# A change to a kernel

A Trainium2 kernel in raw Bass. Each change is traced through the code before it is run; then its result is given, and at the end why.

## The inputs

From the reference program:

~~~python
kernel_name = 'mk_metaformer_d2_conv_nchw256_r4_a02302'
~~~

The reference program's inputs, by name, type and shape:

~~~text
x: float32 [16, 64, 16, 16]
L0_conv_ca_w1: float32 [4, 64]
L0_conv_ca_b1: float32 [4]
L0_conv_ca_w2: float32 [64, 4]
L0_conv_ca_b2: float32 [64]
L0_conv_sa_w: float32 [1, 64, 3, 3]
L0_conv_sa_b: float32 [1]
L0_conv_tp_w1: float32 [4, 64]
L0_conv_tp_b1: float32 [4]
L0_conv_tp_w2: float32 [1, 4]
L0_conv_tp_b2: float32 [1]
L0_ffn_router_w: float32 [8, 64]
L0_ffn_w1: float32 [8, 64, 64]
L0_ffn_b1: float32 [8, 64]
L0_ffn_w2: float32 [8, 64, 64]
L0_ffn_b2: float32 [8, 64]
L1_conv_Wq: float32 [128, 64]
L1_conv_bq: float32 [128]
L1_conv_Wk: float32 [16, 64]
L1_conv_bk: float32 [16]
L1_conv_Wv: float32 [16, 64]
L1_conv_bv: float32 [16]
L1_conv_Wo: float32 [64, 128]
L1_conv_bo: float32 [64]
L1_ffn_Wr: float32 [64, 8]
L1_ffn_br: float32 [8]
L1_ffn_W1: float32 [8, 64, 64]
L1_ffn_b1: float32 [8, 64]
L1_ffn_g1: float32 [8, 64]
L1_ffn_be1: float32 [8, 64]
L1_ffn_m1: float32 [8, 64]
L1_ffn_v1: float32 [8, 64]
L1_ffn_W2: float32 [8, 64, 64]
L1_ffn_b2: float32 [8, 64]
L1_ffn_g2: float32 [8, 64]
L1_ffn_be2: float32 [8, 64]
L1_ffn_m2: float32 [8, 64]
L1_ffn_v2: float32 [8, 64]
L1_ffn_Wo: float32 [8, 64, 64]
L1_ffn_bo: float32 [8, 64]
~~~

## The kernel

This version passes the check below. Parts that the changes do not touch are left out, as marked.

~~~python
from contextlib import ExitStack
import numpy as np
import concourse.bass as bass
from concourse import mybir
F32 = mybir.dt.float32
F32R = mybir.dt.float32r
F16 = mybir.dt.float16
BF16 = mybir.dt.bfloat16
ALU = mybir.AluOpType
ACT = mybir.ActivationFunctionType
AX_X = mybir.AxisListType.X
P = 128
C = 64
B, H, W = 16, 16, 16
N = H * W
HALVES = 2
BH = B // HALVES
COLS = BH * N
Q = 512
NQ = COLS // Q
# ... lines 21 to 23 left out
E = 8
PAIRS = E // 2
HEADS, KD = 8, 16
# ... lines 27 to 34 left out
POS = np.float32(QUANT) * np.float32(C * N - 1)
# ... lines 36 to 38 left out
RANK = C * N - LOW
assert C * N < 4 ** 2 * RANK
# ... lines 41 to 53 left out
STEPS = NQ * PAIRS
# ... lines 55 to 58 left out
def weight_columns():
    return [
        ("center", P), ("mean", P), ("eps", 4), ("tap_th", 40), ("tp_b1", 1), ("tp_w2", P), ("tp_b2", 1),
# ... lines 62 to 68 left out
        ("f_wr", E), ("f_w1", PAIRS * P), ("f_w2", PAIRS * P), ("f_wo", PAIRS * C), ("f_bo", P), ("f_br", E),
# ... lines 70 to 77 left out
def metaformer_kernel(nc, x_dram, weights_dram, out_dram):
    ctx = ExitStack()
    with ctx:
# ... lines 81 to 85 left out
        def w(name, rows=slice(0, P), cols=None):
            a, b = AT[name]
            if cols is not None:
                a, b = a + cols.start, a + cols.stop
            return WT[rows, a:b]
        X = sb("x_resid", [P, COLS])
        HID = sb("hidden_of_all_tokens", [P, BH * COLS])
        QX, QT, SW, REL, AB, SQ, XC, RS = (HID[:, i * COLS:(i + 1) * COLS] for i in range(BH))
# ... lines 94 to 96 left out
        TH = sb("threshold_hidden", [P, 2, Q])
# ... lines 98 to 123 left out
        at = sb("count_at", [P, 4])
# ... lines 125 to 132 left out
        less = XC[:, 0:KEPT * GROUP * KEPT].rearrange("p (i j) -> p i j", i=KEPT)
        LESS = [XC[:, at:at + BH * 4 * n].bitcast(BF16).rearrange("p (b l t) -> p b l t", b=BH, l=8) for at, n in zip((0, 512), SAMPLES)]
# ... lines 135 to 139 left out
        both = sb("order_statistics", [P, 2])
# ... lines 141 to 154 left out
        TILES = B * N // P
# ... lines 156 to 170 left out
        EK = REL[:, 0:Q]
        V = AB[:, 0:Q]
        KT = AB[:, Q:2 * Q]
        MB = AB[:, 1024:2048].rearrange("p (h b c) -> p h b c", h=HALVES, b=BH)
        BD = QX[:, 0:2 * Q].rearrange("p (b n) -> p b n", n=C)
        head_mask4 = sb("head_mask_of_4", [P, C])
        QB = HS
        QS = G
# ... lines 179 to 200 left out
        c2_rows = sb("bn_shift2_rows", [P, PAIRS, E])
        W2S = sb("f_w2_scaled", [P, PAIRS * C])
        f_bias = sb("f_bias", [E, P])
        f_logits = sb("f_logits", [P, 2, E])
        fl_rows = sb("f_logits_rows", [E, N])
        f_max = sb("f_max", [P, 2])
        f_sum = sb("f_sum", [P, 2])
        fT = sb("f_weights_rows", [E, N])
        f_rest = sb("f_weights_rest", [P, 2, E])
        f_parts = sb("f_weights_parts", [P, 2, PARTS * E], BF16)
        fT3 = sb("f_weights_parts_rows", [PARTS * E, N], BF16)
        FW = SW.rearrange("p (e n) -> p e n", e=E)
        FB = REL[:, 0:N]
        HW = HS
        def h1_tile(t):
            return (QX, QT, AB, SQ)[t % H1_TILES // NQ][:, t % NQ * Q:(t % NQ + 1) * Q]
        PS = ctx.enter_context(nc.psum_tensor("ps", [P, 8, Q], F32))
        w_in, w2_in, late_in = sem("weights_in"), sem("weights2_in"), sem("late_weights_in")
        x_in = [sem(f"x_in{q}") for q in range(NQ)]
        xc_ready, xc_copied, sq_ready, var_ready = sem("xc_ready"), sem("xc_copied"), sem("sq_ready"), sem("var_ready")
# ... lines 221 to 240 left out
        ct_ready, ct_out, x_added = sem("ct_ready"), sem("ct_out"), sem("x_added")
        z_ready, gelu_done, cb_ready = sem("z_ready"), sem("gelu_done"), sem("cb_ready")
        hs_ready, w2_done = sem("hs_ready"), sem("w2_done")
        y_taken, top_used = sem("y_taken"), sem("top_used")
# ... lines 245 to 248 left out
        q_ready, q_copied, qmax_ready, qsub_ready = (sem(n) for n in ("q_ready", "q_copied", "qmax_ready", "qsub_ready"))
# ... lines 250 to 256 left out
        diag_ready, a2_ready, wo_in, parts_in, rows_zeroed = sem("diag_ready"), sem("a2_ready"), sem("wo_in"), sem("parts_in"), sem("rows_zeroed")
        c2_ready, c2_out = sem("c2_ready"), sem("c2_out")
        part_ready, t3_ready, t3_out, fw_dve, fw_act = (sem(n) for n in ("part_ready", "t3_ready", "t3_out", "fw_dve", "fw_act"))
        w2s_ready, fbias_ready, fbias_out = sem("w2s_ready"), sem("fbias_ready"), sem("fbias_out")
# ... lines 261 to 265 left out
        def cols(q, n=Q):
            return slice(q * n, (q + 1) * n)
# ... lines 268 to 270 left out
            return ap.rearrange("p (b y x) -> p b y x", b=2, x=PITCH)[:, :, 0:H, 0:W]
        def to_search_layout(b):
            g = b * HALVES * GROUP
            return QT[g:g + HALVES * GROUP, :].rearrange("j (c n) -> j c n", c=C // GROUP), AB[:, b * N:(b + 1) * N]
        class Chain:
            def __init__(self, eng, s):
                self.eng, self.s, self.n = eng, s, 0
            def __call__(self, ins):
                self.n += 1
                ins.then_inc(self.s, 1)
            def wait(self):
# ... lines 282 to 288 stand in the diff
            return 3 if n == 3 else 2 + q % 2
# ... lines 290 to 295 stand in the diff
                pe.wait_ge(ln_taken, 4 * n + q - (n < 3))
            pe.matmul(PS[:, var_bank(n, q)], w("mean"), SQ[:, cols(q)], start=True, stop=True).then_inc(var_ready, 1)
        def ln_pool_square(pool, n, q):
            pool.wait_ge(xc_copied, 4 * n + q + 1)
            pool.tensor_tensor(SQ[:, cols(q)], XC[:, cols(q)], XC[:, cols(q)], ALU.mult).then_inc(sq_ready, 1)
        def ln_act_rstd(act, n, q, eps_col):
            act.wait_ge(var_ready, 4 * n + q + 1)
            if n:
                act.wait_ge(t_ready, 4 * n)
            act.activation(RS[:, cols(q)], PS[:, var_bank(n, q)], ACT.Ln, bias=w("eps", cols=slice(eps_col, eps_col + 1))).then_inc(ln_taken, 1)
            act.wait_ge(ln_taken, 4 * n + q + 1)
            act.activation(RS[:, cols(q)], RS[:, cols(q)], ACT.Exp, scale=-0.5).then_inc(rs_ready, 1)
        def ln_dve_copy(dve, n, q):
            dve.wait_ge(xc_ready, 4 * n + q + 1)
            if n:
                dve.wait_ge(t_ready, 4 * n)
            dve.tensor_copy(XC[:, cols(q)], PS[:, center_bank(n, q)]).then_inc(xc_copied, 1)
        def ln_dve_scale(dve, n, q, t_free=None):
            dve.wait_ge(rs_ready, 4 * n + q + 1)
            dve.wait_ge(xc_copied, 4 * n + q + 1)
            if t_free:
                t_free(q)
            dve.tensor_tensor(T[:, cols(q)], XC[:, cols(q)], RS[:, cols(q)], ALU.mult).then_inc(t_ready, 1)
        def ln_dve(dve, n, t_free=None):
            for q in range(NQ + 3):
                if q < NQ:
                    ln_dve_copy(dve, n, q)
                if q >= 3:
                    ln_dve_scale(dve, n, q - 3, t_free)
        def ln_act(act, n, eps_col):
            for q in range(NQ):
                ln_act_rstd(act, n, q, eps_col)
        def pair(name, p, n=P, rows=slice(0, P)):
            return w(name, rows, slice(p * n, (p + 1) * n))
        LO, HI = slice(0, C), slice(C, P)
        def keep_clock(pe, ap, bank, n):
            for _ in range(n):
                pe.matmul(PS[:, bank, 0:N], ap[:, 0:P], ap[:, 0:N], start=True, stop=True)
# ... lines 334 to 351 left out
        def _(sp):
            x_v = x_dram.rearrange("(h b) c y x -> h c b (y x)", h=HALVES)
            sp.dma_start(WT[:, 0:FIRST], weights_dram[:, 0:FIRST]).then_inc(w_in, 16)
            for q in range(NQ):
                sp.dma_start(X[0:C, cols(q)].rearrange("c (b n) -> c b n", n=N), x_v[0, :, 2 * q:2 * q + 2]).then_inc(x_in[q], 16)
            sp.dma_start(WT[:, FIRST:EARLY], weights_dram[:, FIRST:EARLY]).then_inc(w2_in, 16)
            a, b = AT["f_wo"]
            for own, other in ((LO, HI), (HI, LO)):
                sp.dma_start(wo_other[own, :], weights_dram[other, a:b]).then_inc(wo_in, 16)
# ... lines 361 to 375 left out
            for h in range(HALVES):
                for k in range(PARTS):
                    at = C * h + E * k
                    sp.dma_start(rows32[at:at + E, 0:E * C], weights_dram[0:E, a:a + E * C]).then_inc(parts_in, 16)
                    sp.dma_start(rows32[at:at + E, E * C + h * C:E * C + (h + 1) * C],
# ... lines 381 to 400 left out
            for u in range(NQ):
                sp.wait_ge(x4_ready, 2 * u + 2)
                for h in range(HALVES):
                    sp.dma_start(o_v[h, :, 2 * u:2 * u + 2], X[h * C:(h + 1) * C, cols(u)].rearrange("c (b n) -> c b n", n=N)).then_inc(out_done, 16)
            sp.wait_ge(out_done, 16 * HALVES * NQ)
        @block.tensor
        def _(pe):
            pe.wait_ge(warm_ready, 1)
            keep_clock(pe, XC, 7, 3)
            pe.wait_ge(w_in, 16)
            for q in range(3):
                ln_pe_center(pe, 0, q, lambda q: pe.wait_ge(x_in[q], 32))
            ln_pe_var(pe, 0, 0)
            ln_pe_center(pe, 0, 3, lambda q: pe.wait_ge(x_in[q], 32))
            for q in range(1, NQ):
                ln_pe_var(pe, 0, q)
            pe.wait_ge(w2_in, 16)
            pe.wait_ge(split_set, 4)
            pe.wait_ge(xc_copied, NQ)
# ... lines 420 to 422 left out
            def sample_count(n):
                pe.wait_ge(sample_set, n + 1)
                lhs, rhs, at = ((half_b, sampled, 256), (to_layout, sampled2, 320))[n]
                pe.matmul(PS[:, 2, at:at + (64, 72)[n]], lhs[:, :], rhs[:, :], start=True, stop=True).then_inc(sample_sum, 1)
# ... lines 427 to 431 left out
            def channel_hidden(_):
# ... lines 433 to 436 left out
            def channel_weights(_):
                pe.wait_ge(ca1_out, 2)
                pe.matmul(PS[:, 3, 72:72 + BH], w("ca_w2", slice(0, 8)), ca_h[:, :], start=True, stop=True).then_inc(ca_ready, 1)
            def relative_thresholds():
                pe.wait_ge(th_out, 2)
                pe.wait_ge(xc_copied, NQ)
# ... lines 443 to 463 left out
            def center_input(q):
                pe.wait_ge(*((taps_out, 2), (taps_out, 4), (rel_out, 1), (rel_out, 2))[q])
                pe.matmul(PS[:, center_bank(1, q)], w("center"), X[:, cols(q)], start=True, stop=False, skip_group_check=True)
# ... lines 467 to 512 left out
            def route(q):
# ... lines 514 to 516 left out
                for j in range(4 * q, 4 * q + 4):
                    for h, rows in enumerate((LO, HI)):
# ... lines 519 to 521 left out
            for q in range(NQ):
                pe.wait_ge(gated_ready, q + 1)
                pe.matmul(PS[:, center_bank(1, q)], w("center"), U[:, cols(q)], start=False, stop=True, skip_group_check=True).then_inc(xc_ready, 1)
            for q in range(NQ - 1):
                ln_pe_var(pe, 1, q)
            route(0)
            ln_pe_var(pe, 1, NQ - 1)
            def moe_up(s):
# ... lines 530 to 532 left out
                if s >= 2:
                    pe.wait_ge(gelu_done, 2 * (s - 1))
                for h, rows in enumerate((LO, HI)):
                    z = tile_of(2 * s + h, Z_BANK)
                    for e, out in ((2 * p, LO), (2 * p + 1, HI)):
                        last = pe.matmul(z[out], pair("w1", e, C, rows), T[rows, cols(u)], start=True, stop=True)
# ... lines 539 to 541 left out
            def moe_share(s):
# ... lines 543 to 547 left out
                for h, rows in enumerate((LO, HI)):
# ... lines 549 to 552 left out
                    for e, out in enumerate((LO, HI)):
# ... lines 554 to 566 left out
            def moe_bias(u):
                if u:
                    pe.wait_ge(y_taken, (0, 1, 1, 2)[u])
                if u == 2:
                    pe.wait_ge(gelu_done, 2 * STEPS - 3)
                for k in range(PARTS):
                    for h, out in enumerate((LO, HI)):
                        pe.matmul(PS[out, Y_BANK[u]], B2[:, k, cols(h, C)], CT[:, cols(u)], start=k == 0, stop=False)
            def moe_down(s):
# ... lines 576 to 579 left out
                for h, out in enumerate((LO, HI)):
                    last = pe.matmul(PS[out, Y_BANK[u]], pair("w2", p, C), HID[:, cols(2 * s + h)], start=False, stop=p == PAIRS - 1)
                if p == PAIRS - 1:
                    last.then_inc(w2_done, 1)
            pe.wait_ge(xc_copied, 2 * NQ)
# ... lines 585 to 588 left out
            moe_up(2)
            route(3)
            moe_up(3)
            moe_up(4)
            moe_turn(0)
            moe_up(5)
            moe_share(0)
            moe_up(6)
            moe_up(7)
            for s in range(STEPS):
                if s + AHEAD < STEPS:
# ... lines 600 to 618 stand in the diff
                    pe.matmul(PS[:, query_bank(2 * u + h)].rearrange("p (k c) -> p k c", c=P), ones16[rows, :], BQ[rows, :].unsqueeze(1).to_broadcast([C, 4, P]),
                              start=True, stop=False, skip_group_check=True)
                for k in range(4):
                    for h, rows in enumerate((LO, HI)):
                        last = pe.matmul(PS[:, query_bank(2 * u + h), cols(k, P)], T[rows, cols(4 * u + k, P)], w("wq", rows, cols(h, P)),
                                         start=False, stop=True, skip_group_check=True)
                last.then_inc(q_ready, 1)
            def queries_back(i):
                pe.wait_ge(qn_ready, i + 1)
                pe.wait_ge(*((qs_ready, i - 1) if i >= 2 else (q_copied, 3 + i)))
                for k in range(4):
                    last = pe.transpose(PS[:, 4 + i % 2, cols(k, P)], QB[:, i % 4, cols(k, P)], w("ident"))
                last.then_inc(qt_ready, 1)
            def attend(u):
                pe.wait_ge(qs_ready, 2 * u + 2)
# ... lines 634 to 647 stand in the diff
                    j = b % 4
                    last = pe.matmul(PS[32 * j:32 * j + 32, 6 + b // 4, 0:N], w("wkv", cols=slice(0, 32)), T[:, cols(b, N)], start=True, stop=True)
                if q % 2:
                    last.then_inc(k_ready, 1)
                if q == 2:
                    queries(1)
            pe.wait_ge(ln_taken, 3 * NQ)
# ... lines 655 to 666 stand in the diff
                    last = pe.transpose(PS[:, 6 + g, cols(jj, P)], EK[:, cols(2 * g + jj, P)], w("ident"))
# ... lines 668 to 674 stand in the diff
                g, j = b // 4, b % 4
                for jj in range(2):
                    last = pe.matmul(PS[0:32, 2, cols(b, 32)], V[:, cols(2 * b + jj, 32)], KT[:, cols(4 * (2 * g + jj) + j, 32)], start=jj == 0, stop=jj == 1)
            last.then_inc(cx_ready, 1)
            queries_back(0)
            pe.wait_ge(cx_out, 1)
            for h in range(HALVES):
                last = pe.matmul(PS[:, 3, cols(h, P)], w("to_heads", slice(0, 32), cols(h, P)),
# ... lines 683 to 689 stand in the diff
                    for rows in (LO, HI):
                        last = pe.matmul(PS[rows, 6 + h, cols(b, C)], BD[rows, h * BH + b], w("wo", rows), start=True, stop=True)
                last.then_inc(mb_ready, 1)
            def f_route(q):
                pe.wait_ge(t_ready, 3 * NQ + q + 1)
                for b in (2 * q, 2 * q + 1):
                    last = pe.matmul(PS[0:E, 4, 0:N], w("f_wr"), T[:, cols(b, N)], start=b == 0, stop=b == BH - 1)
                return last
            def center3(u):
                if u == 1:
                    pe.wait_ge(xc_copied, 3 * NQ + 1)
                ln_pe_center(pe, 3, u, lambda q: pe.wait_ge(x3_ready, q + 1))
# ... lines 702 to 719 stand in the diff
                    pe.wait_ge(t_ready, 3 * NQ + u + 1)
                for h, rows in enumerate((LO, HI)):
                    if 2 * s + h >= 3:
                        pe.wait_ge(h1_ready, 2 * s + h - 2)
                    z = tile_of(2 * s + h, Z1_BANK)
# ... lines 725 to 731 stand in the diff
            center3(3)
            pe.wait_ge(q_copied, BH)
            pe.wait_ge(xc_copied, 3 * NQ + 2)
            ln_pe_var(pe, 3, 2)
            f_up(0)
            ln_pe_var(pe, 3, 3)
            f_route(0)
            f_route(1)
            f_up(1)
            f_route(2)
            f_route(3).then_inc(fl_ready, 1)
# ... lines 743 to 747 left out
            def f_mid(s):
# ... lines 749 to 755 left out
                pe.matmul(za[LO], w2[LO], ha[LO], start=True, stop=True)
                pe.matmul(zc[HI], w2[HI], ha[HI], start=True, stop=True)
                pe.matmul(za[HI], w2[LO], hc[LO], start=True, stop=True)
                pe.matmul(zc[LO], w2[HI], hc[HI], start=True, stop=True).then_inc(z2_ready, 1)
            def f_down(s):
# ... lines 761 to 767 left out
                pe.matmul(y1[LO], pair("f_wo", p, C, LO), HW[LO, a], start=first, stop=final)
                pe.matmul(y2[HI], wo_other[HI, cols(p, C)], HW[HI, a], start=first, stop=final)
                pe.matmul(y1[HI], wo_other[LO, cols(p, C)], HW[LO, c], start=first, stop=final)
                pe.matmul(y2[LO], pair("f_wo", p, C, HI), HW[HI, c], start=first, stop=final).then_inc(wo_done, 1)
# ... lines 772 to 780 left out
            def f_weights_spread(g):
                if g >= 2:
                    pe.wait_ge((fw_dve, fw_act)[g % 2], 1)
                for e in (2 * g, 2 * g + 1):
                    last = pe.matmul(PS[:, Y2_BANK[g % 2], cols(e % 2, N)], SEL[0:PARTS * E, e * C:e * C + 1].to_broadcast([PARTS * E, P]), fT3[:, :],
                                     start=True, stop=True)
                last.then_inc(fb_ready, 1)
            def f_bias_spread():
                pe.wait_ge(ft_out, 1)
                pe.matmul(PS[:, Z2_BANK[2], 0:N], f_bias[:, :], fT[:, :], start=True, stop=True).then_inc(fb_ready, 1)
            pe.wait_ge(ln_taken, 4 * NQ)
            pe.wait_ge(xc_copied, 4 * NQ)
# ... lines 793 to 803 left out
            for s in range(STEPS):
                if s + UPS_AHEAD < STEPS:
                    f_up(s + UPS_AHEAD)
                if s + 1 < STEPS:
# ... lines 808 to 815 left out
        def _(act):
            x_v = x_dram.rearrange("(h b) c y x -> h c b (y x)", h=HALVES)
            for q in range(NQ):
                act.dma_start(X[C:P, cols(q)].rearrange("c (b n) -> c b n", n=N), x_v[1, :, 2 * q:2 * q + 2]).then_inc(x_in[q], 16)
# ... lines 820 to 842 left out
            def channel_hidden(_):
                act.wait_ge(ca_ready, 2)
                act.activation(ca_h[:, :], PS[0:8, 3, 64:64 + BH], ACT.Relu, bias=w("ca_b1", slice(0, 8)), scale=1.0 / N).then_inc(ca1_out, 1)
            def channel_weights(_):
# ... lines 847 to 858 left out
            def full_below(n):
# ... lines 860 to 863 left out
                with nc.allow_low_precision(reason="whole numbers up to 2048"):
                    act.activation(SQ[:, 0:COLS - first], QT[:, first:COLS], ACT.Sigmoid, bias=at[:, n + 1:n + 2], scale=-1.0,
# ... lines 866 to 903 left out
            def moe_gelu(s):
                p = s % PAIRS
                act.wait_ge(z_ready, s + 1)
                for t in (2 * s, 2 * s + 1):
                    act.activation(HID[:, cols(t)], tile_of(t, Z_BANK), ACT.Gelu, bias=w("b1", cols=slice(p, p + 1))).then_inc(gelu_done, 1)
# ... lines 909 to 911 left out
            for s in range(STEPS):
# ... lines 913 to 919 left out
            for own in (LO, HI):
                for k, of in enumerate((LO, HI)):
                    act.activation(c2[own, k::HALVES], bn_c[of, PAIRS:], ACT.Copy).then_inc(c2_out, 1)
            for k, own in enumerate((LO, HI)):
                act.activation(c2_rows[own].rearrange("p g e -> p (g e)")[:, k::E + HALVES], bn_c[own, PAIRS:], ACT.Copy).then_inc(c2_ready, 1)
            act.preload_act_table_set("natural_log_exp_and_others")
            ln_act(act, 2, 0)
            def queries_out(i):
                act.wait_ge(q_ready, i // HALVES + 1)
                if i >= 4:
                    act.wait_ge(qt_ready, i - 3)
                act.activation(QB[:, i % 4], PS[:, query_bank(i)], ACT.Copy).then_inc(q_copied, 1)
            def queries_exp(i):
                act.wait_ge(qsub_ready, i + 1)
                act.activation(QB[:, i % 4], QB[:, i % 4], ACT.Exp).then_inc(qexp_ready, 1)
            def queries_store(i):
                act.wait_ge(qt_ready, i + 1)
                if i >= 4:
                    act.wait_ge(a_ready, i // HALVES - 1)
                act.activation(QS[:, i % 4], PS[:, 4 + i % 2], ACT.Copy).then_inc(qs_ready, 1)
            def keys_exp(g):
                act.wait_ge(kb_chain, 2 * g + 2)
                act.activation(EK[:, cols(g, N)], PS[:, 6 + g, 0:N], ACT.Exp, bias=kbias[:, g:g + 1], accum_out=ksum[:, g:g + 1]).then_inc(ek_exp, 1)
            def keys_out(g):
                act.wait_ge(kt_ready, g + 1)
                act.activation(KT[:, cols(g, N)], PS[:, 6 + g, 0:N], ACT.Copy).then_inc(kt_out, 1)
            def mixes_out(h):
                act.wait_ge(mb_ready, h + 1)
                act.activation(MB[:, h], PS[:, 6 + h].rearrange("p (b c) -> p b c", b=BH), ACT.Copy).then_inc(mb_out, 1)
            queries_out(0)
            keys_exp(0)
            queries_out(1)
# ... lines 952 to 986 stand in the diff
                act.wait_ge(z1_ready, s + 1)
                if s == 2:
                    act.wait_ge(a_ready, NQ)
                if 2 * s == H1_TILES - NQ:
                    act.wait_ge(var_ready, 4 * NQ)
                if 2 * s >= H1_TILES:
                    act.wait_ge(z2_ready, s - H1_TILES // 2 + 1)
                for t in (2 * s, 2 * s + 1) if only is None else (2 * s + only,):
                    act.activation(h1_tile(t), tile_of(t, Z1_BANK), ACT.Relu, bias=bn_c[:, p:p + 1], scale=bn_a[:, p:p + 1]).then_inc(h1_ready, 1)
            ln_act_rstd(act, 3, 1, 1)
# ... lines 997 to 1005 left out
            for g in (1, 3):
                act.wait_ge(fb_ready, (2, 5)[g // 2])
                act.activation(FW[:, 2 * g:2 * g + 2], PS[:, Y2_BANK[1]].rearrange("p (g n) -> p g n", g=2), ACT.Copy).then_inc(fw_act, 1)
                if g == 1:
                    act.wait_ge(fb_ready, 3)
                    act.activation(FB[:, :], PS[:, Z2_BANK[2], 0:N], ACT.Copy).then_inc(fb_out, 1)
            for s in range(3, STEPS):
                f_h1(s)
        @block.vector
        def _(dve):
            dve.memset(XC[:, 0:Q], 0.0).then_inc(warm_ready, 1)
# ... lines 1017 to 1022 left out
            for h, rows in enumerate((LO, HI)):
# ... lines 1024 to 1035 left out
            def by_level(ap, n, t):
                return ap.unsqueeze(2).to_broadcast([P, n, 8, t])
            def by_sample(ap, n, t):
                return ap.unsqueeze(3).to_broadcast([P, n, 8, t])
            AB_B = AB.rearrange("p (b n) -> p b n", b=BH)
            for first, last in ((0, 6), (6, BH)):
                n, t = last - first, SAMPLES[0]
                dve.wait_ge(abs_ready, last // 2)
                dve.tensor_tensor(LESS[0][:, first:last], by_level(AB_B[:, first:last, SAMPLE_AT[0]:SAMPLE_AT[0] + t], n, t),
                                  by_sample(ladder[:, 0].unsqueeze(1).to_broadcast([P, n, 8]), n, t), ALU.is_lt).then_inc(less_set, 1)
# ... lines 1046 to 1053 left out
            dve.scalar_tensor_tensor(ladder2[:, :, :], coarse[:, :].unsqueeze(2).to_broadcast([P, BH, 8]), LEVELS[0],
                                     ladder[:, 1].unsqueeze(1).to_broadcast([P, BH, 8]), ALU.mult, ALU.add).then_inc(ladder_set, 1)
# ... lines 1056 to 1066 left out
            dve.scalar_tensor_tensor(under2[:, 0:64].rearrange("p (b l) -> p b l", b=BH), PS[:, 2, 320:384].rearrange("p (b l) -> p b l", b=BH), QUANT * C * SAMPLES[1],
                                     w("gt_sel").unsqueeze(2).to_broadcast([P, BH, 8]), ALU.is_lt, ALU.mult).then_inc(under_set, 1)
# ... lines 1069 to 1072 left out
            for k in range(2):
                dve.tensor_scalar(at[:, k:k + 1], fine[:, :], LEVELS[1], LEVELS[1] / 2 + (2 * k - 1) * APART, ALU.mult, ALU.add).then_inc(at_set, 1)
            def full_below(n):
# ... lines 1076 to 1079 left out
                with nc.allow_low_precision(reason="whole numbers up to 2048"):
                    dve.tensor_scalar(XC[:, 0:last], QT[:, 0:last], at[:, t:t + 1], None, ALU.is_lt, ALU.add,
# ... lines 1082 to 1095 left out
            dve.tensor_scalar(at[:, 2:3], miss[:, 0:1], slope[:, 2:3], at[:, 0:1], ALU.mult, ALU.add).then_inc(at_set, 1)
# ... lines 1097 to 1102 left out
            dve.tensor_scalar(at[:, 3:4], miss[:, 1:2], slope[:, 2:3], at[:, 2:3], ALU.mult, ALU.add).then_inc(at_set, 1)
            full_below(2)
            start(dve.tensor_scalar(base[:, 2:3], slope[:, 2:3], REACH, at[:, 3:4], ALU.mult, ALU.add))
# ... lines 1106 to 1115 left out
            def count_below(n):
                dve.wait_ge(thr_ready, n)
                with nc.allow_low_precision(reason="whole numbers up to 2048"):
                    dve.tensor_scalar(XC[:, 0:DVE_COLS], QT[:, 0:DVE_COLS], thr[:, 0:1], None, ALU.is_lt, ALU.add,
# ... lines 1120 to 1123 left out
            def set_bit(n):
                dve.wait_ge(counted, n)
                dve.tensor_scalar(bit[:, :], PS[:, 0, 0:1], PS[:, 0, 1:2], C * N - RANK + 0.5, ALU.add, ALU.is_lt).then_inc(bit_ready, 1)
# ... lines 1127 to 1137 left out
            pick(dve.scalar_tensor_tensor(XC[:, :], QT[:, :], high[:, 0:1], QT[:, :], ALU.is_lt, ALU.mult))
            pick.wait()
            pick(dve.max(kept[:, :], XC[:, :]))
# ... lines 1141 to 1147 left out
            dve.tensor_tensor(spread[:, 0:GROUP * KEPT].rearrange("p (g k) -> p g k", k=KEPT), w("mask8").unsqueeze(2).to_broadcast([P, GROUP, KEPT]),
                              kept[:, :].unsqueeze(1).to_broadcast([P, GROUP, KEPT]), ALU.mult).then_inc(pick_ready, 1)
# ... lines 1150 to 1152 left out
            pick(dve.tensor_tensor(less, PS[:, 1, 0:GROUP * KEPT].unsqueeze(1).to_broadcast([P, KEPT, GROUP * KEPT]),
                                   kept[:, :].unsqueeze(2).to_broadcast([P, KEPT, GROUP * KEPT]), ALU.is_lt))
# ... lines 1155 to 1162 left out
            dve.tensor_tensor(spread2[:, :, :], w("mask8").unsqueeze(1).to_broadcast([P, 2, GROUP]),
                              picked1[:, :].unsqueeze(2).to_broadcast([P, 2, GROUP]), ALU.mult).then_inc(pick_ready, 1)
# ... lines 1165 to 1178 left out
            with dve.If(dve.value_load(fail_int[0:1, 0:1], min_val=0, max_val=P * P) > 0):
# ... lines 1180 to 1182 left out
                dve.tensor_scalar(XC[:, :], QT[:, :], thr[:, 0:1], None, ALU.is_gt).then_inc(chain_v, 1)
# ... lines 1184 to 1186 left out
                dve.tensor_tensor_reduce(out=XC[:, :], in0=XC[:, :], in1=QX[:, :], scale=1.0, scalar=0.0, op0=ALU.mult, op1=ALU.max,
# ... lines 1188 to 1195 left out
                dve.tensor_scalar(flag[:, :], PS[:, 0, 1:2], C * N - RANK + 1.5, None, ALU.is_lt).then_inc(chain_v, 1)
# ... lines 1197 to 1210 left out
            for q in range(NQ + 1):
                if q < NQ:
                    for b in (2 * q, 2 * q + 1):
                        c = cols(b, N)
# ... lines 1215 to 1222 left out
            def by_token(ap, g, n=E):
                return ap[:, cols(g, T16)].unsqueeze(2).to_broadcast([P, T16, n])
            def of(ap, g):
                return ap[:, cols(g, T16)]
            rank = w("expert_rank").unsqueeze(1).to_broadcast([P, T16, E])
# ... lines 1228 to 1292 left out
            def moe_scale(s):
                for t in (2 * s, 2 * s + 1):
                    dve.wait_ge(gelu_done, t + 1)
# ... lines 1296 to 1298 left out
            def moe_add(u):
                dve.wait_ge(w2_done, u + 1)
                dve.wait_ge(x_added, u + 1)
                dve.tensor_tensor(X[:, cols(u)], PS[:, Y_BANK[u]], X[:, cols(u)], ALU.add).then_inc(y_taken, 1)
# ... lines 1303 to 1311 left out
            route_lead(1)
            moe_scale(4)
            moe_add(0)
            moe_scale(5)
            route_shares(1)
            route_combine(1)
            moe_scale(6)
            route_parts(1)
            moe_scale(7)
            shares_out(1)
            for s in range(TURNED, STEPS):
# ... lines 1323 to 1331 stand in the diff
                dve.wait_ge(k_ready, g + 1)
                dve.reduce_max(kmax[:, g:g + 1], PS[:, 6 + g, 0:N], AX_X).then_inc(kmax_ready, 1)
                dve.wait_ge(kmax_ready, g + 1)
                dve.wait_ge(kb_in, 80)
                dve.tensor_scalar(kmax[:, g:g + 1], kmax[:, g:g + 1], kb4[:, 0:1], None, ALU.add).then_inc(kb_chain, 1)
                dve.wait_ge(kb_chain, 2 * g + 1)
                dve.tensor_scalar(kbias[:, g:g + 1], kmax[:, g:g + 1], -1.0, kb4[:, 0:1], ALU.mult, ALU.add).then_inc(kb_chain, 1)
            def keys_scale(g):
                dve.wait_ge(ek_exp, g + 1)
                dve.reciprocal(krec[:, g:g + 1], ksum[:, g:g + 1]).then_inc(krec_ready, 1)
                dve.wait_ge(krec_ready, g + 1)
                dve.tensor_scalar(EK[:, cols(g, N)], EK[:, cols(g, N)], krec[:, g:g + 1], None, ALU.mult).then_inc(ek_ready, 1)
# ... lines 1344 to 1346 left out
                dve.wait_ge(q_copied, i + 1)
                if i >= 4:
                    dve.wait_ge(qsub_ready, i - 3)
                dve.reduce_max(qmax[:, i % 4], by_head(QB[:, i % 4]), AX_X).then_inc(qmax_ready, 1)
            def queries_sum(i):
                dve.wait_ge(qexp_ready, i + 1)
                dve.tensor_reduce(qsum[:, i % 2], by_head(QB[:, i % 4]), AX_X, ALU.add).then_inc(qsum_ready, 1)
                dve.wait_ge(qsum_ready, i + 1)
                if i >= 4:
                    dve.wait_ge(qn_ready, i - 3)
                dve.reciprocal(qrec[:, i % 4], qsum[:, i % 2]).then_inc(qrec_ready, 1)
# ... lines 1358 to 1380 stand in the diff
                dve.tensor_tensor(BD[:, h * BH:(h + 1) * BH].rearrange("p b (g d) -> p b g d", d=KD),
# ... lines 1382 to 1388 stand in the diff
            queries_sum(4)
            queries_max(6)
            attn_add(0)
            queries_sum(5)
            queries_max(7)
            ln_dve_copy(dve, 3, 0)
# ... lines 1395 to 1403 stand in the diff
            ln_dve_scale(dve, 3, 1)
            ln_dve_scale(dve, 3, 2)
            ln_dve_scale(dve, 3, 3)
            f = Chain(dve, fl_chain)
            dve.wait_ge(fl_ready, 1)
            f(dve.tensor_copy(fl_rows[:, :], PS[0:E, 4, 0:N]))
            dve.wait_ge(fl_ready, 2)
            f(dve.scalar_tensor_tensor(f_logits[:, :, :], PS[:, 4, 0:2 * E].rearrange("p (t e) -> p t e", e=E), 1.0 / B,
                                       w("f_br").unsqueeze(1).to_broadcast([P, 2, E]), ALU.mult, ALU.add))
            f.wait()
            f(dve.reduce_max(f_max[:, :], f_logits[:, :, :], AX_X))
            f.wait()
            f(dve.tensor_tensor(f_logits[:, :, :], f_logits[:, :, :], f_max[:, :].unsqueeze(2).to_broadcast([P, 2, E]), ALU.subtract))
# ... lines 1417 to 1421 left out
            dve.tensor_tensor(f_logits[:, :, :], f_logits[:, :, :], f_sum[:, :].unsqueeze(2).to_broadcast([P, 2, E]), ALU.mult).then_inc(fw_ready, 1)
            def f_scale(s):
# ... lines 1424 to 1427 left out
                for t, e in ((2 * s, 2 * p), (2 * s + 1, 2 * p + 1)):
                    dve.scalar_tensor_tensor(HW[:, t % PAIRS].rearrange("p (b n) -> p b n", n=N), tile_of(t, Z2_BANK).rearrange("p (b n) -> p b n", n=N),
                                             neg_c2[:, e:e + 1], FW[:, e].unsqueeze(1).to_broadcast([P, 2, N]), ALU.max, ALU.mult).then_inc(hw_ready, 1)
            def f_add(u):
                dve.wait_ge(wo_done, PAIRS * (u + 1))
                dve.wait_ge(bias_added, 2 * u + 2)
                dve.tensor_tensor(X[:, cols(u)], PS[:, Y2_BANK[0]], X[:, cols(u)], ALU.add).then_inc(x4_ready, 1)
                dve.wait_ge(x4_ready, 2 * u + 1)
                dve.tensor_tensor(X[:, cols(u)], PS[:, Y2_BANK[1]], X[:, cols(u)], ALU.add).then_inc(x4_ready, 1)
# ... lines 1437 to 1445 left out
            dve.tensor_copy(fT3[:, :], PS[0:PARTS * E, 5].bitcast(BF16)[:, 0:N]).then_inc(t3_out, 1)
            dve.wait_ge(ft_ready, 1)
            dve.tensor_copy(fT[:, :], PS[0:E, Z2_BANK[2], 0:N]).then_inc(ft_out, 1)
# ... lines 1449 to 1453 left out
            for s in range(STEPS):
# ... lines 1455 to 1459 left out
        def _(pool):
# ... lines 1461 to 1469 left out
            for q in range(NQ):
                ln_pool_square(pool, 0, q)
                if q == 1:
                    pool.wait_ge(w2_in, 16)
                    pool.wait_ge(split_set, 1)
                    for at in (0, 64):
                        pool.tensor_copy(TAP_W[:, at:at + 32].rearrange("p (h r) -> p h r", h=HALVES)[:, :, 0:TAPS],
# ... lines 1477 to 1483 left out
            pool.tensor_copy(TAP_SUM[:, :].rearrange("p (h c) -> p h c", h=HALVES), parity[:, 4:6].unsqueeze(2).to_broadcast([P, HALVES, C])).then_inc(split_set, 1)
# ... lines 1485 to 1488 left out
            pool.tensor_tensor(half_ident[:, :], w("ident", cols=LO), w("ident", cols=HI), ALU.add)
# ... lines 1490 to 1508 left out
            for q in range(NQ):
                pool.tensor_tensor(U[:, cols(q)].rearrange("p (b n) -> p b n", n=N), T[:, cols(q)].rearrange("p (b n) -> p b n", n=N),
                                   CW[:, 2 * q:2 * q + 2].unsqueeze(2).to_broadcast([P, 2, N]), ALU.mult).then_inc(chain_g, 1)
# ... lines 1512 to 1519 left out
            for q in range(NQ):
                ln_pool_square(pool, 1, q)
# ... lines 1522 to 1525 left out
            pool.tensor_tensor(a2_diag[:, :, :], half_ident[:, :].unsqueeze(1).to_broadcast([P, PAIRS, C]),
                               bn_a[:, PAIRS:].unsqueeze(2).to_broadcast([P, PAIRS, C]), ALU.mult).then_inc(bn_chain, 1)
# ... lines 1528 to 1532 left out
            pool.tensor_tensor(head_mask4[:, :], w("head_mask", cols=LO), w("head_mask", cols=HI), ALU.add).then_inc(mask4_ready, 1)
            pool.memset(c2_rows[:, :, :], 0.0).then_inc(zeroed, 1)
            pool.wait_ge(t_ready, 2 * NQ)
            for u in range(NQ):
                pool.wait_ge(hs_ready, 2 * PAIRS * u + 1)
                for b in (2 * u, 2 * u + 1):
                    pool.tensor_tensor(X[:, cols(b, N)], X[:, cols(b, N)], U[:, cols(b, N)], ALU.add).then_inc(x1_ready, 1)
                    pool.wait_ge(x1_ready, b + 1)
                    last = pool.tensor_tensor(X[:, cols(b, N)], X[:, cols(b, N)], T[:, cols(b, N)], ALU.add)
                last.then_inc(x_added, 1)
            pool.wait_ge(c2_out, 4)
            pool.tensor_scalar(neg_c2[:, :], c2[:, :], -1.0, 0.0, ALU.mult, ALU.add).then_inc(c2_ready, 1)
            for q in range(NQ):
                ln_pool_square(pool, 2, q)
            def queries_sub(i):
                pool.wait_ge(qmax_ready, i + 1)
                q3 = QB[:, i % 4].rearrange("p (g d) -> p g d", d=KD)
                pool.tensor_tensor(q3, q3, qmax[:, i % 4].unsqueeze(2).to_broadcast([P, 32, KD]), ALU.subtract).then_inc(qsub_ready, 1)
            def queries_norm(i):
                pool.wait_ge(qrec_ready, i + 1)
                q3 = QB[:, i % 4].rearrange("p (g d) -> p g d", d=KD)
                pool.tensor_tensor(q3, q3, qrec[:, i % 4].unsqueeze(2).to_broadcast([P, 32, KD]), ALU.mult).then_inc(qn_ready, 1)
            queries_sub(0)
# ... lines 1556 to 1564 stand in the diff
            pool.wait_ge(xc_ready, 4 * NQ)
            for b in range(BH):
                pool.tensor_tensor(X[:, cols(b, N)], X[:, cols(b, N)], FB[:, :], ALU.add).then_inc(bias_added, 1)
def pack_weights(v):
    a = np.zeros((P, NCOL), np.float32)
    def put(name, rows, value, cols=slice(None)):
        lo, hi = AT[name]
        a[rows, lo:hi][:, cols] = value
    half = [slice(0, C), slice(C, P)]
    eye = np.eye(C, dtype=np.float32)
    put("eps", slice(None), np.array([1e-6, 1e-5, 1e-3, 0], np.float32))
# ... lines 1576 to 1582 left out
    for h, rows in enumerate(half):
        put("center", rows, eye - 1 / C, slice(h * C, (h + 1) * C))
# ... lines 1585 to 1604 left out
        for part, (k_w, k_b) in enumerate((("L1_conv_Wk", "L1_conv_bk"), ("L1_conv_Wv", "L1_conv_bv"))):
            at = slice((2 * part + h) * KD, (2 * part + h + 1) * KD)
            put("wkv", rows, v[k_w].T, at)
            put("kv_bias", at, v[k_b][:, None])
        put("to_heads", slice(h * KD, (h + 1) * KD), np.tile(np.eye(KD), (1, HEADS)), slice(h * P, (h + 1) * P))
        put("bo", rows, v["L1_conv_bo"][:, None])
        put("f_bo", slice(0, E), v["L1_ffn_bo"], slice(h * C, (h + 1) * C))
# ... lines 1612 to 1625 left out
        rows = half[e % 2]
        put("f_w2", rows, v["L1_ffn_W2"][e], slice(e * C, (e + 1) * C))
    put("f_wo", slice(None), v["L1_ffn_Wo"].reshape(PAIRS, P, C).transpose(1, 0, 2).reshape(P, PAIRS * C))
# ... lines 1629 to 1640 left out
~~~

## The check

Each version is built for the chip and then run in the instruction-level simulator with its race detector on. The run must end, and the outputs must be finite and agree with the reference within bounds. A version can fail by a data race, a semaphore race, a deadlock, NaN or inf, wrong values, a read of memory that it has not written, or a refusal by the build. The simulator fills memory that was never written with NaN and refuses most reads of bytes that still belong to an earlier tile.

## Change 1, to the kernel above

~~~diff
--- before.py
+++ after.py
@@ -282,7 +282,7 @@
                 self.eng.wait_ge(self.s, self.n)
         block = ctx.enter_context(nc.Block())
         def center_bank(n, q):
-            return ((0, 1, 5, 6), (4, 5, 6, 7), (0, 1, 4, 5), (2, 2, 5, 6))[n][q]
+            return ((0, 1, 5, 6), (4, 5, 6, 7), (5, 7, 0, 1), (2, 2, 5, 6))[n][q]
         def query_bank(i):
             return i % 2 + (4 if i // HALVES == 1 else 0)
         def var_bank(n, q):
@@ -290,6 +290,13 @@
         def ln_pe_center(pe, n, q, x_wait):
             x_wait(q)
             pe.matmul(PS[:, center_bank(n, q)], w("center"), X[:, cols(q)], start=True, stop=True).then_inc(xc_ready, 1)
+        def ln_pe_center_crossed(pe, q):
+            pe.wait_ge(y_taken, q + 1)
+            for b, outs in ((0, (LO, HI)), (1, (HI, LO))):
+                at = slice(q * Q + b * N, q * Q + (b + 1) * N)
+                for rows, out in zip((LO, HI), outs):
+                    last = pe.matmul(PS[out, center_bank(2, q), cols(b, N)], w("center", rows, rows), X[rows, at], start=True, stop=True)
+            last.then_inc(xc_ready, 1)
         def ln_pe_var(pe, n, q):
             pe.wait_ge(sq_ready, 4 * n + q + 1)
             if 4 * n + q >= 2:
@@ -600,19 +607,30 @@
                     moe_up(s + AHEAD)
                 if s + 1 < STEPS:
                     moe_share(s + 1)
+                if s == STEPS - 1:
+                    pe.wait_ge(gelu_done, 2 * STEPS)
+                    ln_pe_center_crossed(pe, 0)
+                    ln_pe_center_crossed(pe, 1)
                 moe_down(s)
                 if s == TURNED - 2:
                     moe_turn(1)
-            pe.wait_ge(gelu_done, 2 * STEPS)
+            ln_pe_center_crossed(pe, 2)
+            ln_pe_var(pe, 2, 0)
+            ln_pe_center_crossed(pe, 3)
             pe.wait_ge(diag_ready, 1)
             pe.matmul(PS[:, 6, 0:PAIRS * C], w("mean"), a2_diag[:, :, :].rearrange("p g c -> p (g c)"), start=True, stop=True).then_inc(a2_ready, 1)
-            for q in range(NQ):
-                ln_pe_center(pe, 2, q, lambda q: pe.wait_ge(y_taken, q + 1))
-            for q in range(NQ):
-                ln_pe_var(pe, 2, q)
+            ln_pe_var(pe, 2, 1)
+            ln_pe_var(pe, 2, 2)
+            pe.wait_ge(c2_ready, 3)
+            pe.wait_ge(wo_in, 32)
+            for p in range(PAIRS):
+                last = pe.matmul(PS[0:E, 4, 0:P].rearrange("p (d c) -> p d c", d=HALVES), c2_rows[:, p],
+                                 pair("f_wo", p, C).unsqueeze(1).to_broadcast([P, HALVES, C]), start=p == 0, stop=p == PAIRS - 1)
+            last.then_inc(fbias_ready, 1)
+            ln_pe_var(pe, 2, 3)
             def queries(u):
                 if u == 1:
-                    pe.wait_ge(xc_copied, 3 * NQ)
+                    pe.wait_ge(fbias_out, 1)
                 if u >= 2:
                     pe.wait_ge(q_copied, 4 * u - 6)
                 for h, rows in enumerate((LO, HI)):
@@ -634,14 +652,14 @@
                 if u >= 2:
                     pe.wait_ge(x3_ready, u - 1)
                 for b in range(2):
-                    for h in range(HALVES):
-                        last = pe.matmul(PS[cols(h, C), 6 + u % 2, cols(b, N)], MB[:, h, 2 * u + b], QS[:, (2 * u + h) % 4, cols(b, N)], start=True, stop=True)
+                    for h, out in enumerate(((LO, HI), (HI, LO))[b]):
+                        last = pe.matmul(PS[out, 6 + u % 2, cols(b, N)], MB[:, h, 2 * u + b], QS[:, (2 * u + h) % 4, cols(b, N)], start=True, stop=True)
                 last.then_inc(a_ready, 1)
             pe.wait_ge(bq_stacked, 16 * HALVES * PARTS)
             for q in range(NQ):
                 pe.wait_ge(t_ready, 2 * NQ + q + 1)
                 if q == 0:
-                    pe.wait_ge(xc_copied, 2 * NQ + 2)
+                    pe.wait_ge(xc_copied, 3 * NQ)
                     queries(0)
                     pe.wait_ge(w2s_ready, HALVES)
                 for b in (2 * q, 2 * q + 1):
@@ -655,12 +673,6 @@
             for t in range(16):
                 last = pe.matmul(PS[:, 3, cols(t, 32)], T[:, cols(t, P)], w("wkv", cols=slice(32, 64)), start=True, stop=True)
             last.then_inc(v_ready, 1)
-            pe.wait_ge(c2_ready, 3)
-            pe.wait_ge(wo_in, 32)
-            for p in range(PAIRS):
-                last = pe.matmul(PS[0:E, 2, 0:P].rearrange("p (d c) -> p d c", d=HALVES), c2_rows[:, p],
-                                 pair("f_wo", p, C).unsqueeze(1).to_broadcast([P, HALVES, C]), start=p == 0, stop=p == PAIRS - 1)
-            last.then_inc(fbias_ready, 1)
             def keys_turn(g):
                 pe.wait_ge(ek_ready, g + 1)
                 for jj in range(2):
@@ -668,7 +680,7 @@
                 last.then_inc(kt_ready, 1)
             keys_turn(0)
             keys_turn(1)
-            pe.wait_ge(fbias_out, 1)
+            queries(2)
             pe.wait_ge(v_out, 1)
             pe.wait_ge(kt_out, 2)
             for b in range(BH):
@@ -683,7 +695,6 @@
                                  CTX[:, :].rearrange("p (b h d) -> p h b d", b=BH, h=HALVES)[:, h], start=True, stop=True)
             last.then_inc(heads_ready, 1)
             queries_back(1)
-            queries(2)
             def mixes(h):
                 pe.wait_ge(bd_ready, h + 1)
                 for b in range(BH):
@@ -702,18 +713,19 @@
             mixes(0)
             mixes(1)
             queries_back(2)
+            queries(3)
             queries_back(3)
-            queries(3)
             pe.wait_ge(mb_out, HALVES)
             attend(0)
             queries_back(4)
             center3(0)
             queries_back(5)
             attend(1)
-            ln_pe_var(pe, 3, 0)
             queries_back(6)
+            attend(2)
             center3(1)
             queries_back(7)
+            ln_pe_var(pe, 3, 0)
             def f_up(s):
                 u, p = s // PAIRS, s % PAIRS
                 if p == 0:
@@ -725,7 +737,6 @@
                     for e, out in ((2 * p, LO), (2 * p + 1, HI)):
                         last = pe.matmul(z[out], pair("f_w1", e, C, rows), T[rows, cols(u)], start=True, stop=True)
                 last.then_inc(z1_ready, 1)
-            attend(2)
             attend(3)
             center3(2)
             ln_pe_var(pe, 3, 1)
@@ -952,35 +963,35 @@
             keys_exp(1)
             queries_exp(0)
             queries_out(2)
+            queries_exp(1)
             act.wait_ge(v_ready, 1)
             act.activation(V[:, :], PS[:, 3], ACT.Copy).then_inc(v_out, 1)
             keys_out(0)
             keys_out(1)
-            queries_exp(1)
             queries_out(3)
+            queries_exp(2)
             act.wait_ge(cx_ready, 1)
             act.wait_ge(kb_in, 80)
             act.activation(CTX[:, :], PS[0:32, 2, 0:N], ACT.Identity, bias=vb[:, 0:1]).then_inc(cx_out, 1)
-            queries_exp(2)
             queries_store(0)
-            queries_store(1)
             queries_out(4)
             queries_exp(3)
+            queries_store(1)
+            queries_out(5)
             mixes_out(0)
             mixes_out(1)
+            queries_exp(4)
             queries_store(2)
-            queries_out(5)
-            queries_exp(4)
+            queries_out(6)
             queries_store(3)
-            queries_out(6)
             queries_exp(5)
+            queries_out(7)
             queries_store(4)
-            queries_out(7)
             queries_exp(6)
             queries_store(5)
             queries_exp(7)
+            queries_store(6)
             ln_act_rstd(act, 3, 0, 1)
-            queries_store(6)
             queries_store(7)
             def f_h1(s, only=None):
                 p = s % PAIRS
@@ -1323,9 +1334,13 @@
                 moe_scale(s)
                 if s % PAIRS == 0:
                     moe_add(s // PAIRS - 1)
+            ln_dve_copy(dve, 2, 0)
+            ln_dve_copy(dve, 2, 1)
             moe_add(NQ - 1)
-            dve.wait_ge(a2_ready, 1)
-            for s, rows in enumerate((LO, HI)):
+            ln_dve_copy(dve, 2, 2)
+            ln_dve_copy(dve, 2, 3)
+            def middle_scaled(s, rows):
+                dve.wait_ge(a2_ready, 1)
                 dve.tensor_tensor(W2S[rows, :].rearrange("p (g c) -> p g c", c=C), PS[rows, 6, 0:PAIRS * C].rearrange("p (g c) -> p g c", c=C),
                                   w("f_w2", rows).rearrange("p (g s c) -> p g s c", s=HALVES, c=C)[:, :, s], ALU.mult).then_inc(w2s_ready, 1)
             def keys_max(g):
@@ -1358,23 +1373,26 @@
             def attn_add(u):
                 dve.wait_ge(a_ready, u + 1)
                 dve.scalar_tensor_tensor(X[:, cols(u)], PS[:, 6 + u % 2], w("bo"), X[:, cols(u)], ALU.add, ALU.add).then_inc(x3_ready, 1)
-            for q in range(NQ + 2):
-                if q < NQ:
-                    ln_dve_copy(dve, 2, q)
-                if q >= 2:
-                    ln_dve_scale(dve, 2, q - 2, lambda _: dve.wait_ge(x_added, NQ))
+            for q in range(NQ):
+                ln_dve_scale(dve, 2, q, lambda _: dve.wait_ge(x_added, NQ))
+                if q == 0:
+                    middle_scaled(0, LO)
+                if q == 1:
+                    middle_scaled(1, HI)
+                if q == 2:
+                    dve.wait_ge(fbias_ready, 1)
+                    dve.tensor_tensor(f_bias[:, :], PS[0:E, 4, 0:P], w("f_bo", slice(0, E)), ALU.add).then_inc(fbias_out, 1)
             keys_max(0)
             queries_max(0)
             keys_max(1)
             keys_scale(0)
             queries_max(1)
+            queries_sum(0)
             keys_scale(1)
-            dve.wait_ge(fbias_ready, 1)
-            dve.tensor_tensor(f_bias[:, :], PS[0:E, 2, 0:P], w("f_bo", slice(0, E)), ALU.add).then_inc(fbias_out, 1)
-            queries_sum(0)
             queries_max(2)
             queries_sum(1)
             queries_max(3)
+            queries_sum(2)
             dve.wait_ge(heads_ready, 1)
             dve.wait_ge(mask4_ready, 1)
             for h in range(HALVES):
@@ -1382,7 +1400,6 @@
                                   PS[:, 3, cols(h, P)].rearrange("p (b d) -> p b d", b=BH).unsqueeze(2).to_broadcast([P, BH, HEADS // 2, KD]),
                                   head_mask4[:, :].rearrange("p (g d) -> p g d", d=KD).unsqueeze(1).to_broadcast([P, BH, HEADS // 2, KD]),
                                   ALU.mult).then_inc(bd_ready, 1)
-            queries_sum(2)
             queries_max(4)
             queries_sum(3)
             queries_max(5)
@@ -1395,9 +1412,9 @@
             queries_sum(6)
             attn_add(1)
             queries_sum(7)
-            ln_dve_scale(dve, 3, 0, lambda _: dve.wait_ge(q_ready, NQ))
             ln_dve_copy(dve, 3, 1)
             attn_add(2)
+            ln_dve_scale(dve, 3, 0, lambda _: dve.wait_ge(q_ready, NQ))
             attn_add(3)
             ln_dve_copy(dve, 3, 2)
             ln_dve_copy(dve, 3, 3)
@@ -1556,9 +1573,8 @@
             for i in range(1, BH):
                 queries_sub(i)
                 queries_norm(i - 1)
-            ln_pool_square(pool, 3, 0)
             queries_norm(BH - 1)
-            for u in range(1, NQ):
+            for u in range(NQ):
                 ln_pool_square(pool, 3, u)
             pool.wait_ge(fb_out, 1)
             pool.wait_ge(x3_ready, NQ)
~~~

### Trace

**Step 1. Hunks in order.**
- `center_bank(2, q)`: (0,1,4,5) becomes (5,7,0,1).
- New `ln_pe_center_crossed`: four 64-row matmuls per q into one bank; odd images change halves.
- End of the MoE loop on PE: crossed(0) and crossed(1) go before `moe_down(15)`; the rest is reordered with var, the `a2` matmul (bank 6) and the f_bias matmul (bank 2 becomes bank 4).
- `queries(1)` waits `fbias_out`; `queries(0)` waits `xc_copied` 12.
- `attend`: output halves are crossed for b=1.
- `queries(2)`, `queries(3)`, `attend(2)`, var(3,0) move on PE.
- ACT: order of exp, out, store and mixes_out.
- DVE: layer-2 copies go around `moe_add(3)`; `middle_scaled` and f_bias go into the scale loop; sums and scale(3,0) move.
- Pool: square(3,0) follows the last norm.

**Step 2. Values under the crossing.** For b=1, X rows LO go to out HI and rows HI to LO. `w("center", rows, rows)` takes rows 0:64 with columns 0:64, or 64:128 with 64:128, which is where `put("center", rows, eye - 1 / C, slice(h * C, (h + 1) * C))` places the blocks. So T holds odd images with halves exchanged. The printed `wkv`, `kv_bias` and `to_heads` packing uses the same values for both halves, and K, V, context and queries stay within one (position, image). `attend` sends position 0 of b=1 to HI, undoing the exchange before `attn_add`. The packing of `wq` and `wo` is left out. Values come back to the right images.

**Step 3. XC against HID.** XC is slot 6 of HID, tiles 24 to 27; SQ is 20 to 23; RS is 28 to 31. Copy(2,0) writes tile 24 while MoE is unfinished. It waits `xc_ready` 9, from crossed(0), which PE issues after `moe_down(14)`; matmuls complete in program order, so the reads of tiles 0 to 29 are over. `moe_down(15)` reads tiles 30 and 31, which are RS q=2 and q=3, and these are written only after var(2,2), later on PE. No overlap.

**Step 4. Waits at the end of MoE.** Crossed(0) and (1) need `y_taken` 1 and 2, given by `moe_add(0)` and `moe_add(1)`, before DVE reaches its copies. DVE copies 0 and 1, then `moe_add(3)` waits `w2_done` 4 from `moe_down(15)`, which needs no copy. Crossed(2) needs `y_taken` 3 (s=12) and crossed(3) needs 4. Var(2,0) waits `sq_ready` 9; Pool reaches it after `x_added` and `c2_out`. Var(2,2) needs `ln_taken` 9, and ACT's c2 work precedes `ln_act(act, 2, 0)`. No cycle.

**Step 5. Banks in that stretch.** Crossed writes 5 and 7 after `gelu_done` 32, so Z reads are over. Crossed(2) writes bank 0 and var(2,0) bank 2 with `moe_add(3)` possibly still reading `Y_BANK[3]`. The definition of `Y_BANK` is left out, as is the share bank, so nothing is concluded. Bank 6 is written by `a2`, read by `middle_scaled`, and keys wait `w2s_ready` 2. Bank 4 holds f_bias after `y_taken` 4; `queries(1)` waits `fbias_out`. Banks 0 and 1 for `queries(0)` and bank 7 for keys are covered by `xc_copied` 12.

**Step 6. f_bias and W2S order.** PE needs `c2_ready` 3: two from ACT before layer 2, one from Pool before its squares. DVE waits `fbias_ready` after scale(2,2), whose var(2,2) precedes f_bias on PE. `middle_scaled(1)` follows scale(2,1), whose var also precedes the keys. These progress.

**Step 7. Queries, first trips.** `queries(2)` writes banks 0 and 1 after `q_copied` 2. DVE sum0 needs exp0, which ACT issues after `keys_exp(1)`; that needs `kb_chain` 4 from keys_max(1), earlier on DVE. exp1 needs `qsub` 2, and max1 precedes sum0. exp2 precedes CTX, needs max2, which follows keys_scale(1). sum2 before `heads_ready` needs exp2, not CTX. These all move.

**Step 8. Middle and last trips.** `queries(3)` needs `q_copied` 6; out(5) stands before `mixes_out` and needs `qt_ready` 2 and `q_ready` 3. store(4) needs `a_ready` 1: attend(0) precedes queries_back(4) on PE. attend(2) needs `qs_ready` 6, store(5), which needs `a_ready` 1; its bank 6 needs `x3_ready` 1. queries_back(7) needs norm7, from exp7, which ACT issues right after store(5). var(3,0) then needs the square after norm7. ACT's rstd(3,0) follows store(6) (`qt_ready` 7, `a_ready` 2), and store(7) follows it; attend(3) waits `qs_ready` 8. DVE scale(3,0) before attn_add(3) needs only rstd(3,0). center3(2) in bank 5 comes after attend(3), so store(7) has read it. No cycle and no overwritten bank.

**Step 9. Row tiles inside one bank.** Could the four matmuls of a crossed centre meet in PSUM? Order for q=0, bank 5:
1. rows 0:64, out 0:64, columns 0:256.
2. rows 64:128, out 64:128, columns 0:256.
3. rows 0:64, out 64:128, columns 256:512.
4. rows 64:128, out 0:64, columns 256:512.

Matmuls 2 and 3 use different row groups, so the array may run them together; both write partitions 64:128 of bank 5. Matmul 4 does the same against matmul 1 in partitions 0:64. The Trainium skill (PSUM) says different row tiles may not access one bank at once, that software must synchronise them, and that two such writes of one tiling mode to one bank and quadrant raise PSUM_COLLISION. Disjoint columns do not help, since the conflict goes by bank and quadrant. In-order completion is no separation: the TensorE page gives starts about 4 ns apart. No wait stands between the matmuls; only the last has `then_inc(xc_ready, 1)`.

Does the surrounding code show this pattern? `f_mid` puts row LO in `za` and row HI in `zc`; `f_down` puts LO in `y1` and HI in `y2`; `moe_up` gives each h its own tile. `mixes` shares a bank between row tiles but in different quadrants. The new helper alone, among printed lines, mixes two row tiles in one bank and quadrant with no wait between them. The suspicion stands.

**Step 10. Is `attend` the same?** `MB[:, h, ...]` spans all 128 rows, so there is one row tile, and only output halves change. It does not share the fault.

**Step 11. Weighing.** Scheduling, aliasing and values hold where printed; `Y_BANK` is unseen. The one fault found is the unsynchronised row-tile pair in each of the four crossed centres, a PSUM bank conflict, met first at crossed(0). What is uncertain is whether the race detector looks at two TensorE writes in queue order. The forecast is a data race, with a pass as the alternative if it does not.

Verdict before the run: it fails with a data race (chance of passing: 45 in 100).

### Result

The version failed with a data race.

~~~text
PsumBankConflict: PSUM bank conflict (core 0): PE WRITE(ps) and the earlier PE WRITE(ps) both use PSUM bank 5, partitions 64-95, and nothing orders them: the earlier instruction is PE instruction #309 and engine PE is only synchronized with PE instructions through #299. PSUM collision: two Tensor Engine matmuls from different row tiles (stationary operands at SBUF partitions 64 and 0, tiling mode 64x64) write the same PSUM bank quadrant (partitions 64-127 and 64-127) without ordering. The PE array runs different row tiles of one tiling mode concurrently; on trn2 this is NRT error 1004 (PSUM_COLLISION) at 4 or more fp32 columns per matmul and silently wrong sums at 1-2 columns.
Prior Instruction I-633 :  PE Matmult out=[dt.float32@ps_set+264704:[[4096, 64], [1, 256]]] in=[dt.float32@x_resid_set+131072:[[2048, 64], [1, 256]], dt.float32@weights_set+337536:[[5273, 64], [1, 64]]] start_tensor_calc=True stop_tensor_calc=True tile_size=(64, 64) tile_position=(64, 64) 
Current Instruction I-634 :  PE Matmult out=[dt.float32@ps_set+264960:[[4096, 64], [1, 256]]] in=[dt.float32@x_resid_set+256:[[2048, 64], [1, 256]], dt.float32@weights_set:[[5273, 64], [1, 64]]] start_tensor_calc=True stop_tensor_calc=True tile_size=(64, 64) tile_position=(0, 64) 
~~~

## Trying a fix

Step 9 found this: I-633 (rows 64:128) and I-634 (rows 0:64) both write bank 5, partitions 64-127, unordered. A repair must order the row tiles or leave one; contracting all 128 rows leaves one, for all four centres, without a further semaphore.

~~~diff
--- before.py
+++ after.py
@@ -295,6 +295,6 @@
             for b, outs in ((0, (LO, HI)), (1, (HI, LO))):
                 at = slice(q * Q + b * N, q * Q + (b + 1) * N)
-                for rows, out in zip((LO, HI), outs):
-                    last = pe.matmul(PS[out, center_bank(2, q), cols(b, N)], w("center", rows, rows), X[rows, at], start=True, stop=True)
+                for part, out in zip((LO, HI), outs):
+                    last = pe.matmul(PS[out, center_bank(2, q), cols(b, N)], w("center", cols=part), X[:, at], start=True, stop=True)
             last.then_inc(xc_ready, 1)
         def ln_pe_var(pe, n, q):
~~~

Every crossed matmul now uses one full row tile, as `attend` does, so nothing inside a centre collides. The other half's rows of `center` are packed as zeros, and X is finite and covered by `y_taken`, so values stay the same. The counts do not change. The remaining risk is a second fault behind this one, likely at the unseen `Y_BANK` beside var(2,0), or in the reordered query stretch. A pass is expected. Chance of passing: 82 in 100.

The patched version passed the check.

The run confirms that with one row tile left in the crossed centres, the reported collision is gone and no second fault appears; the patched version was not run on a chip. The patch cures the fault and adds no wait. It keeps the crossing. The try's sentence that a repair must order the row tiles or leave one is too strict: a separate bank for each row tile, as `queries` has through `query_bank(2 * u + h)`, would also keep them apart. The forecast's zeros in `center` and its remark on `Y_BANK` rest partly on left-out lines.

## Why change 1 failed

The deciding rule is in the Trainium skill's PSUM page and in the message: two row tiles of one tiling mode may not write one bank and quadrant without synchronisation, and disjoint columns do not help. Before the change, `ln_pe_center` made each centre with one matmul over all rows, so there was no second row tile to collide. The fault is one that a chip would meet: at four or more fp32 columns the page measured error 1004, and here there are 256.

The trace in hindsight. Step 9 decided it: "Matmuls 2 and 3 use different row groups" is exactly the reported pair.

Step 8 has one false statement: scale(3,0) "needs only rstd(3,0)". `ln_dve_scale` also waits `xc_copied` 13, and its `t_free` waits `q_ready` 4. Both come earlier, from copy(3,0) on DVE and `queries(3)` on PE, so the absence of a cycle there still stands.

Steps 2 and 5 rested partly on left-out lines: the packing of `wq` and `wo`, and `Z_BANK` and `Y_BANK`. The result settles step 11's doubt: the detector does compare two TensorE writes in queue order when they come from different row tiles of one tiling mode and write the same PSUM bank and quadrant. The patched version ran to the end, with the change's other hunks in place, and showed no fault in its values, waits or banks.

To carry over. When a full-height matmul is split into row tiles, list row tile, bank and quadrant for each piece. Two row tiles of one tiling mode writing one bank and quadrant need separate banks, separate quadrants as in `mixes`, or a wait or an explicit drain, even with disjoint columns and one issuing queue; contracting over all rows, with zero weights for the other half, avoids the second row tile altogether.
